# A change to a kernel

A Trainium2 kernel in raw Bass. Each change is traced through the code before it is run; then its result is given, and at the end why.

## The inputs

From the reference program:

~~~python
kernel_name = 'mk_seq_postln_d1_jaxref_r8_83b021'
~~~

The reference program's inputs, by name, type and shape:

~~~text
L0_attn_embeddings: float32 [8, 512, 128]
L0_attn_W_Q: float32 [128, 128]
L0_attn_W_K: float32 [128, 128]
L0_attn_W_V: float32 [128, 128]
L0_ffn_gate_w: float32 [128, 8]
L0_ffn_gate_b: float32 [8]
L0_ffn_w1: float32 [8, 128, 512]
L0_ffn_b1: float32 [8, 512]
L0_ffn_w2: float32 [8, 512, 128]
L0_ffn_b2: float32 [8, 128]
L0_ffn_ln_g: float32 [128]
L0_ffn_ln_b: float32 [128]
~~~

## The kernel

This version passes the check below. Parts that the changes do not touch are left out, as marked.

~~~python
from contextlib import ExitStack
import concourse.bass as bass
from concourse import mybir
F32 = mybir.dt.float32
F16 = mybir.dt.float16
BF16 = mybir.dt.bfloat16
I32 = mybir.dt.int32
U32 = mybir.dt.uint32
U8 = mybir.dt.uint8
ALU = mybir.AluOpType
ACT = mybir.ActivationFunctionType
AX = mybir.AxisListType
P = 128
GROUPS = (5, 3)
# ... lines 15 to 21 stand in the diff
MASKED = -1e30
RSQRT_MAGIC = float(0x5F3759DF)
def moe_block(nc, emb, W_Q, W_K, W_V, gate_w, gate_b, w1, b1, w2, b2, ln_g, ln_b, out):
    B, S, D = emb.shape
    E, _, F = w1.shape
    TB = S // P
    NT = B * TB
    N = NT * P
    FC = F // P
    TOPK = 2
    SCALE = float(D) ** -0.5
    G = len(GROUPS)
    assert D == P and TB == 4 and sum(GROUPS) == B and E == 8 and G == 2
    group_b0 = [sum(GROUPS[:g]) for g in range(G)]
    group_tiles = [nb * TB * TOPK + E - 1 for nb in GROUPS]
# ... lines 37 to 40 left out
    J = sum(group_tiles)
    MOST_TILES = max(group_tiles)
    BODIES = -(-J // UNROLL)
    LAST = J - (BODIES - 1) * UNROLL
    BOUND = group_first[1] // UNROLL
    BLOCKS = 2 * E - 1
    ROW = D + 2
    GATE, BACK = D, D + 1
# ... lines 49 to 51 left out
    with ctx:
        def sb(name, shape, dt=F32):
            return ctx.enter_context(nc.sbuf_tensor(name, shape, dt))
        def sem(name):
            return ctx.enter_context(nc.semaphore(name))
# ... lines 57 to 59 left out
        before = sb("before", [P, P], F16)
# ... lines 61 to 78 left out
        negmax = sb("negmax", [P, NT])
        rowsum = sb("rowsum", [P, NT])
# ... lines 81 to 87 left out
        rows = sb("rows", [P, TOPK, NT, ROW])
        gw = sb("gw", [P, E])
        gb = sb("gb", [P, E])
        lng = sb("lng", [P, D])
        lnb = sb("lnb", [P, D])
        logits = sb("logits", [P, TB, E])
        top = sb("top", [P, TB, E])
# ... lines 95 to 101 stand in the diff
        place = sb("place", [P, TB * E])
        picked_place = sb("picked_place", [P, TOPK, TB * E])
        slot_f = sb("slot_f", [P, TOPK * TB])
        slot_of = sb("slot_of", [P, B, TOPK * TB], U32)
        count = sb("count", [1, E])
# ... lines 107 to 111 left out
        skipped = sb("skipped", [1, MOST_TILES, E])
        passed_n = sb("passed_n", [1, MOST_TILES])
        skipped_n = sb("skipped_n", [1, MOST_TILES])
        pad_at = sb("pad_at", [1, G, E], I32)
# ... lines 116 to 121 stand in the diff
        b1_rows = sb("b1_rows", [E * FC, P])
        b1_cols = sb("b1_cols", [P, E * FC])
        bias_f = sb("bias_f", [LO + E, D])
# ... lines 125 to 131 stand in the diff
        h = sb("h", [P, RING, F])
        y = sb("y", [P, UNROLL, D])
        SETS = []
        for g, nb in enumerate(GROUPS):
            t0, m = group_b0[g] * TB, nb * TB // 2
            SETS += [(t0, t0 + m, g), (t0 + m, t0 + 2 * m, g)]
        pair = sb("pair", [P, TOPK, NT, D])
        sum_stats = sb("sum_stats", [P, NT, 6])
        sum_moments = sb("sum_moments", [P, NT, 2])
        sum_var, sum_tmp = sb("sum_var", [P, NT]), sb("sum_tmp", [P, NT])
        sum_rstd, sum_shift = sb("sum_rstd", [P, NT]), sb("sum_shift", [P, NT])
# ... lines 143 to 149 stand in the diff
        w_loaded = sem("w_loaded")
        gate_loaded, b1_loaded = sem("gate_loaded"), sem("b1_loaded")
        small_loaded = sem("small_loaded")
        x_loaded = [sem(f"x_loaded{b}") for b in range(B)]
        ew_loaded = sem("ew_loaded")
# ... lines 155 to 164 left out
        rstd_ready, rows_copied = sem("rstd_ready"), [sem(f"rows_copied{b}") for b in range(B)]
        logits_psum, logits_read = sem("logits_psum"), sem("logits_read")
        gap_ready, egap_ready = sem("gap_ready"), sem("egap_ready")
        both_ready = sem("both_ready")
        route_psum, route_read = sem("route_psum"), sem("route_read")
        dispatch_ready, numbers_ready = sem("dispatch_ready"), sem("numbers_ready")
        dispatched = [sem(f"dispatched{g}") for g in range(G)]
        padded_out = [sem(f"padded_out{g}") for g in range(G)]
        emptied = sem("emptied")
        bias_loaded, bias_ready = sem("bias_loaded"), sem("bias_ready")
# ... lines 175 to 181 stand in the diff
        y_returned = [sem(f"y_returned{s}") for s in range(UNROLL)]
        pair_loaded = [sem(f"pair_loaded{n}") for n in range(len(SETS))]
        added = [sem(f"added{n}") for n in range(len(SETS))]
        x1_ready = sem("x1_ready")
        moments_ready = [sem(f"moments_ready{n}") for n in range(len(SETS))]
# ... lines 187 to 193 stand in the diff
        def xn(t):
            return rows[:, 0, t, 0:D]
        def returns_of(g):
            end = group_first[g] + group_tiles[g]
            return [16 * len(range(s, end, UNROLL)) for s in range(UNROLL)]
        LOAD_AT = group_first[1] + 8
        ADD_AT = group_first[1] + 3
        FINAL_AT = group_first[1] + 8
        UNITS_A_TILE = 2
        EARLY_TILES, LATE_TILES = (SETS[n][1] - SETS[n][0] for n in (0, 2))
        LATE_ACT = LATE_TILES // 4 * 2
        NORM_AT = ((0, 0, FINAL_AT + 6), (1, 0, FINAL_AT + 11), (0, 1, FINAL_AT + 17))
        @block.sync
        def _(sp):
            emb_t = emb.rearrange("b (t p) d -> b p t d", p=P)
            def load_x(b):
                sp.dma_start(x[:, b * TB:(b + 1) * TB, :], emb_t[b]).then_inc(x_loaded[b], 16)
            def copy_rows(b):
                tiles = slice(b * TB, (b + 1) * TB)
                sp.wait_ge(xn_ready, b + 1)
                sp.dma_start(rows[:, 1, tiles, 0:D], rows[:, 0, tiles, 0:D]).then_inc(rows_copied[b], 16)
            def fill_pads(g, e, at):
                sp.dma_start(slots[bass.ds(at, P), :], empty[:, g * BLOCKS + e, :]).then_inc(padded_out[g], 16)
            def pad_rows(g):
                _, at = nc.values_load_multi_w_load_instructions(
                    pad_at[0:1, g, :], engines=[mybir.EngineType.SP], min_val=0, max_val=SLOTS - P,
                    skip_runtime_bounds_check_because="a region has room for a tile behind its last row")
                return at
            def tile_rows(first, n):
                _, at = nc.values_load_multi_w_load_instructions(
# ... lines 224 to 243 stand in the diff
            sp.dma_start(wv[:], W_V).then_inc(w_loaded, 16)
            load_x(1)
            sp.dma_start(b1_rows[:], b1.rearrange("e (c p) -> (e c) p", p=P)).then_inc(b1_loaded, 16)
            sp.dma_start(gw[:], gate_w).then_inc(gate_loaded, 16)
            sp.dma_start(gb[:], gate_b.rearrange("(a e) -> a e", a=1).broadcast_to([P, E])).then_inc(gate_loaded, 16)
            load_x(2)
            for r in (0, LO):
                sp.dma_start(bias_f[r:r + E, :], b2).then_inc(bias_loaded, 16)
            for b in range(3, B):
                load_x(b)
# ... lines 254 to 259 stand in the diff
            for g in range(G):
                first = region_0[g] + region[g] * E
                sp.dma_start(slots[first:first + (E - 1) * P, :].rearrange("(j p) w -> p j w", p=P),
                             empty[:, g * BLOCKS + E:(g + 1) * BLOCKS, :]).then_inc(emptied, 16)
            for b in range(group_b0[1]):
                copy_rows(b)
            copy_rows(group_b0[1])
# ... lines 267 to 274 stand in the diff
            sp.wait_ge(dispatched[0], 16 * TOPK * GROUPS[0] * TB)
            sp.wait_ge(padded_out[0], 16 * E)
            sp.wait_ge(emptied, 16 * G)
            for s, at in enumerate(tile_rows(0, UNROLL)):
                load_slots(s, at)
            copy_rows(rest[-1])
# ... lines 281 to 293 stand in the diff
                    load_slots(s, at[s])
                    if isinstance(i, int):
                        for n, (t0, t1, g) in enumerate(SETS):
                            if g == 0 and j == LOAD_AT + 2 * n:
                                if n == 0:
                                    for r, done in enumerate(returns_of(0)):
                                        sp.wait_ge(y_returned[r], done)
                                load_pair(n)
            with sp.Fori(1, BOUND - 1) as i:
                body(i)
            sp.wait_ge(numbers_ready, 2)
            for e, at in enumerate(pad_rows(1)):
                fill_pads(1, e, at)
            for i in range(BOUND - 1, BODIES):
                body(i)
            for r, done in enumerate(returns_of(1)):
                sp.wait_ge(y_returned[r], done)
# ... lines 311 to 314 left out
            for n, (t0, t1, _) in enumerate(SETS):
                sp.wait_ge(res_ready[n], (t1 - t0) // 2)
                sp.dma_start(out_p[:, t0:t1, :], pair[:, 1, t0:t1, :]).then_inc(stored, 16)
            sp.wait_ge(stored, 16 * len(SETS))
        @block.tensor
        def _(pe):
# ... lines 321 to 327 left out
            def project_g(b):
                pe.wait_ge(xT_ready, b + 1)
                nc.tensor.matmul(A0[:], mqk[:], xT[:], start=True, stop=True).then_inc(g_psum, 1)
# ... lines 331 to 370 left out
            def transpose_xn(b):
                pe.wait_ge(xn_ready, b + 1)
                if b:
                    pe.wait_ge(logits_read, b)
                    pe.wait_ge(route_read, b)
                else:
                    pe.wait_ge(b1_ready, 1)
                for t in range(TB):
                    m = nc.tensor.transpose(A1[:, t * P:(t + 1) * P], xn(b * TB + t), ident[:])
                m.then_inc(xnT_psum, 1)
            def gate(b):
                pe.wait_ge(xnT_ready, b + 1)
                if b == 0:
                    pe.wait_ge(gate_loaded, 32)
                for t in range(TB):
                    m = nc.tensor.matmul(A1[:, t * E:(t + 1) * E], xnT[:, t * P:(t + 1) * P], gw[:], start=True, stop=True)
                m.then_inc(logits_psum, 1)
            def prefix_sums(b):
                pe.wait_ge(both_ready, b + 1)
                where = prefix_psum
                nc.tensor.matmul(where, before[:], both[:, b % 2, :, :].rearrange("p t e -> p (t e)"), start=True, stop=False)
                for t in range(TB):
                    m = nc.tensor.matmul(where[:, (t + 1) * E:].rearrange("p (t e) -> p t e", e=E), ones_h[:],
                                         both[:, b % 2, t:t + 1, :].broadcast_to([P, TB - t, E]),
                                         start=False, stop=(t == TB - 1))
                m.then_inc(route_psum, 1)
            def step(b):
# ... lines 398 to 413 left out
                if b < B - 1:
                    scores(b + 1)
                if b:
                    gate(b - 1)
            pe.wait_ge(const_ready, FIRST_CONST)
            pe.wait_ge(w_loaded, 48)
            nc.tensor.transpose(A1[:, 0:P], wq[:], ident[:])
            nc.tensor.transpose(A1[:, P:2 * P], wk[:], ident[:]).then_inc(wT_psum, 1)
            transpose_x(0)
            pe.wait_ge(wT_ready, 1)
            nc.tensor.matmul(A1[:, 2 * P:3 * P], wqkT[:, 0:P], wqkT[:, P:2 * P], start=True, stop=True).then_inc(m_psum, 1)
            pe.wait_ge(m_ready, 1)
            project_g(0)
            project_v(0)
            scores(0)
            pe.wait_ge(b1_loaded, 16)
# ... lines 430 to 439 stand in the diff
            pe.wait_ge(v_ready, B)
            pe.wait_ge(pT_ready, B * UNITS)
            pe.wait_ge(attn_read, B)
            def transpose_slots(i, s):
                pe.wait_ge(slot_loaded[s], i * 16 + 16)
                if not isinstance(i, int) or i or s > 1:
                    pe.wait_ge(slotT_ready, i * UNROLL + (s - 1))
                nc.tensor.transpose(psT[s % 2][:, 0:P], slot_x[:, s, 0:D], ident[:]).then_inc(slotT_psum, 1)
            def one_hot(e):
# ... lines 449 to 458 stand in the diff
                if not isinstance(j, int) or j > 1:
                    pe.wait_ge(y_ready, j - 1)
                o = psY[s % 2][:, 0:D]
                nc.tensor.matmul(o, one_hot(e), bias[:], start=True, stop=False)
                for c in range(FC):
                    w2_c = w2_all[:].bitcast(U8)[:, 4 * c * D:][:, bass.ds(e[0], 4 * D)].bitcast(F32)
                    m = nc.tensor.matmul(o, h[:, s % RING, c * P:(c + 1) * P], w2_c, start=False, stop=(c == FC - 1))
                m.then_inc(y_psum, 1)
            def expert_numbers(first, n):
                _, e = nc.values_load_multi_w_load_instructions(expert_of[0:1, bass.ds(first, n)],
                                                                engines=[mybir.EngineType.PE], min_val=0, max_val=E - 1,
                                                                skip_runtime_bounds_check_because="table_link() computes 0 .. E - 1")
                return [(pe.snap(k * (4 * FC * D)), pe.snap(k * (2 * P))) for k in e]
            def body(i, first=False, last=False):
                tiles = LAST if last else UNROLL
                e = expert_numbers(i * UNROLL, tiles + LAG)
                for s in range(tiles):
                    if s + AHEAD < tiles:
# ... lines 477 to 488 stand in the diff
            body(0, first=True)
            with pe.Fori(1, BOUND) as i:
                body(i)
            pe.wait_ge(numbers_ready, 2)
            with pe.Fori(BOUND, BODIES - 1) as i:
                body(i)
            body(BODIES - 1, last=True)
            e = expert_numbers(J, LAG)
            for s in range(LAG):
                contract(J - LAG + s, (J - LAG + s) % UNROLL, e[s])
        @block.scalar
        def _(act):
            def copy_g(b):
                act.wait_ge(g_psum, b + 1)
                nc.scalar.activation(gT[:], A0[:], ACT.Copy).then_inc(g_ready, 1)
            def copy_v(b):
                act.wait_ge(v_psum, b + 1)
                nc.scalar.activation(v[:].rearrange("p t d -> p (t d)"), A0[:], ACT.Copy).then_inc(v_ready, 1)
            def copy_xnT(b):
                act.wait_ge(xnT_psum, b + 1)
                nc.scalar.activation(xnT[:], A1[:], ACT.Copy).then_inc(xnT_ready, 1)
            def copy_probsT(b, u):
                act.wait_ge(pT_psum, b * UNITS + (u + 1))
                a, n = OFF[UNIT[u][0]], OFF[UNIT[u][-1] + 1] - OFF[UNIT[u][0]]
                nc.scalar.activation(probsT[:, a:a + n], (T0, T1, T0)[u][:, 0:n], ACT.Copy).then_inc(pT_ready, 1)
            def normalise_x(b):
                act.wait_ge(rstd_ready, b + 1)
                for t in range(TB):
                    m = nc.scalar.activation(xn(b * TB + t), z[:, t, :], ACT.Identity, bias=shift[:, t:t + 1], scale=rstd[:, t:t + 1])
                m.then_inc(xn_ready, 1)
            def exponentials(b):
                for u in range(UNITS):
                    act.wait_ge(negmax_ready, b * UNITS + (u + 1))
                    for i in UNIT[u]:
                        col = slice(b * TB + i, b * TB + i + 1)
                        m = nc.scalar.activation(probs[:, OFF[i]:OFF[i + 1]], score[i], ACT.Exp,
                                                 bias=negmax[:, col], accum_out=rowsum[:, col])
                    m.then_inc(probs_ready, 1)
# ... lines 527 to 536 stand in the diff
                copy_probsT(b, 0)
                copy_probsT(b, 1)
# ... lines 539 to 545 stand in the diff
                if b < B - 1:
                    copy_v(b + 1)
                if b:
                    copy_xnT(b - 1)
                if b < B - 1:
                    exponentials(b + 1)
            act.wait_ge(ones_ready, 1)
            nc.scalar.activation(egap[:, 0:1], ones[:, 0:1], ACT.Exp)
            act.wait_ge(wT_psum, 1)
            nc.scalar.activation(wqkT[:], A1[:, 0:2 * P], ACT.Copy).then_inc(wT_ready, 1)
            act.wait_ge(m_psum, 1)
            nc.scalar.activation(mqk[:], A1[:, 2 * P:3 * P], ACT.Copy, scale=SCALE).then_inc(m_ready, 1)
            copy_xT(0)
            copy_g(0)
            copy_v(0)
# ... lines 561 to 579 stand in the diff
                t0 = SETS[n][0]
                act.wait_ge(moments_ready[n], second + 1)
                for t in range(t0 + first, t0 + end, 2):
                    for k in (t, t + 1):
# ... lines 584 to 603 stand in the diff
                body(i, last=(i == BODIES - 1))
            for n, second, at in NORM_AT:
                done = max(0, min(2 * (J - at), EARLY_TILES))
                if done < EARLY_TILES:
                    normalise(n, second, done, EARLY_TILES)
            normalise(1, 1, 0, EARLY_TILES)
            normalise(2, 0, 0, LATE_TILES)
            normalise(3, 0, 0, LATE_TILES)
            normalise(2, 1, 0, LATE_TILES)
            normalise(3, 1, 0, LATE_ACT)
        @block.vector
        def _(dve):
# ... lines 616 to 622 left out
            def residual(b):
                dve.wait_ge(attn_psum, b + 1)
                vec.reciprocal(rinv[:], rowsum[:, b * TB:(b + 1) * TB])
                dve.drain()
# ... lines 627 to 647 left out
            def norm_and_choose(b, norm=True, choose=True):
# ... lines 649 to 654 left out
                if choose:
                    dve.wait_ge(logits_psum, b)
                    vec.tensor_tensor(logits[:], A1[:, 0:TB * E].rearrange("p (t e) -> p t e", t=TB),
                                      gb[:].rearrange("p (a e) -> p a e", a=1).broadcast_to([P, TB, E]), ALU.add).then_inc(logits_read, 1)
                dve.drain()
# ... lines 660 to 665 left out
                dve.drain()
# ... lines 667 to 673 left out
                dve.drain()
# ... lines 675 to 681 left out
                if norm:
                    dve.drain()
                    rsqrt_step(1, rstd[:], var[:], square[:])
                if choose:
                    if not norm:
                        dve.drain()
                    vec.tensor_tensor(both[:, buf, 0:TB, :], chosen[:, buf, 0, :, :], chosen[:, buf, 1, :, :], ALU.add).then_inc(both_ready, 1)
                if norm:
                    for i in range(2, 8):
                        dve.drain()
                        rsqrt_step(i, rstd[:], var[:], square[:])
                    dve.drain()
                    vec.scalar_tensor_tensor(out=shift[:].rearrange("p (t a) -> p t a", a=1), in0=moments[:, :, 0:1], scalar=-1.0,
                                             in1=rstd[:].rearrange("p (t a) -> p t a", a=1), op0=ALU.mult, op1=ALU.mult).then_inc(rstd_ready, 1)
            ROUTE_LINKS = 4
            def route_link(b, q):
                g = 0 if b < group_b0[1] else 1
                tiles, buf = slice(b * TB, (b + 1) * TB), b % 2
                so_far = first_place[:, g, :] if b == group_b0[g] else running[:, buf, :]
                if q == 0:
                    dve.wait_ge(route_psum, b + 1)
                    vec.tensor_tensor(place[:].rearrange("p (t e) -> p t e", e=E),
                                      prefix_psum[:, 0:TB * E].rearrange("p (t e) -> p t e", e=E),
                                      so_far.rearrange("p (a e) -> p a e", a=1).broadcast_to([P, TB, E]), ALU.add)
                    vec.tensor_tensor(running[:, 1 - buf, :], prefix_psum[:, TB * E:], so_far, ALU.add).then_inc(route_read, 1)
# ... lines 707 to 720 stand in the diff
                done = running[0:1, (group_b0[g] + GROUPS[g]) % 2, :]
                by_tile = "p (a e) -> p a e"
                if q == 0:
                    vec.tensor_tensor(count[:], done, first_place[0:1, g, :], ALU.subtract)
                    vec.tensor_copy(pad_at[:, g, :], done)
                elif q == 1:
                    vec.tensor_scalar(padded_i[:], count[:], float(P - 1), None, ALU.add)
                elif q == 2:
                    vec.tensor_scalar(padded_i[:], padded_i[:], -P, None, ALU.bitwise_and)
                elif q == 3:
                    vec.tensor_copy(padded[:], padded_i[:])
                elif q == 4:
                    vec.tensor_tensor_scan(ends[:], ones[0:1, :], padded[:], 0.0, ALU.mult, ALU.add)
                    vec.tensor_scalar(skip[:], padded[:], -1.0, float(region[g]), ALU.mult, ALU.add)
                elif q == 5:
                    vec.tensor_tensor(passed[:, 0:nt, :],
                                      tile_start[:, 0:nt].rearrange("p (t a) -> p t a", a=1).broadcast_to([1, nt, E]),
                                      ends[:].rearrange(by_tile, a=1).broadcast_to([1, nt, E]), ALU.is_ge)
                elif q == 6:
                    vec.tensor_reduce(passed_n[:, 0:nt], passed[:, 0:nt, :], AX.X, ALU.add)
                    vec.tensor_tensor(skipped[:, 0:nt, :], passed[:, 0:nt, :],
                                      skip[:].rearrange(by_tile, a=1).broadcast_to([1, nt, E]), ALU.mult)
                else:
                    vec.tensor_scalar(expert_of[:, LAG + j0:LAG + j0 + nt], passed_n[:, 0:nt], float(E - 1), None, ALU.min)
                    vec.tensor_reduce(skipped_n[:, 0:nt], skipped[:, 0:nt, :], AX.X, ALU.add)
                    dve.drain()
                    vec.tensor_tensor(row_of[:, j0:j0 + nt], skipped_n[:, 0:nt], tile_row[:, g, 0:nt], ALU.add).then_inc(numbers_ready, 1)
            def step(b):
                if b > 1:
                    for q in range(ROUTE_LINKS):
                        route_link(b - 2, q)
                        dve.drain()
                    if b - 2 == group_b0[1] - 1:
                        for q in range(TABLE_LINKS):
                            table_link(0, q)
                            dve.drain()
# ... lines 757 to 760 left out
            def split_biases():
                dve.wait_ge(bias_loaded, 32)
                low = slice(LO, LO + E)
                vec.tensor_scalar(bias_f[low, :], bias_f[low, :], BSCALE, None, ALU.mult).then_inc(bias_ready, 1)
                vec.tensor_scalar(bias[0:E, :], bias_f[0:E, :], BSCALE, None, ALU.mult).then_inc(bias_ready, 1)
# ... lines 766 to 774 left out
            vec.tensor_copy(b1_cols[:], A1[:, 0:E * FC]).then_inc(b1_ready, 1)
            step(0)
            dve.wait_ge(gate_loaded, 32)
            dve.wait_ge(const_ready, NCONST)
            step(1)
# ... lines 780 to 790 stand in the diff
                vec.tensor_copy(slot_back[:, bass.ds(j, 1)], slot_x[:, s % UNROLL, BACK:ROW])
            def weigh(i, s):
                dve.wait_ge(y_psum, i * UNROLL + (s + 1))
                if not isinstance(i, int) or i:
                    dve.wait_ge(y_returned[s], i * 16)
                vec.tensor_scalar(y[:, s, :], psY[s % 2][:, 0:D], slot_x[:, s, GATE:GATE + 1], None, ALU.mult).then_inc(y_ready, 1)
            def set_stats(n, first, end):
                t0 = SETS[n][0]
                for t in range(t0 + first, t0 + end):
                    vec.bn_stats(sum_stats[:, t, :], pair[:, 0, t, :])
            def set_moments(n):
                t0, t1, _ = SETS[n]
                for t in range(t0, t1):
                    vec.bn_aggr(sum_moments[:, t, :], sum_stats[:, t, :])
            def set_rstd(n, third):
                t0, t1, _ = SETS[n]
                rstd_, var_, tmp_ = sum_rstd[:, t0:t1], sum_var[:, t0:t1], sum_tmp[:, t0:t1]
                one = "p (t a) -> p t a"
                if third == 0:
                    vec.tensor_scalar(var_.rearrange(one, a=1), sum_moments[:, t0:t1, 1:2], EPS, None, ALU.add)
                    dve.drain()
                for q in ((0, 1), (2, 3, 4), (5, 6, 7))[third]:
                    rsqrt_step(q, rstd_, var_, tmp_)
                    dve.drain()
                if third == 2:
                    vec.scalar_tensor_tensor(out=sum_shift[:, t0:t1].rearrange(one, a=1), in0=sum_moments[:, t0:t1, 0:1],
                                             scalar=-1.0, in1=sum_rstd[:, t0:t1].rearrange(one, a=1),
                                             op0=ALU.mult, op1=ALU.mult).then_inc(moments_ready[n], 1)
            def times_ln_g(n, first, end):
                t0 = SETS[n][0]
                z_ = pair[:, 1, t0 + first:t0 + end, :]
                vec.tensor_tensor(z_, z_, lng[:].rearrange("p (a d) -> p a d", a=1).broadcast_to([P, end - first, D]), ALU.mult)
            def plus_residual(n, first, end):
                t0 = SETS[n][0]
                tiles = slice(t0 + first, t0 + end)
                vec.tensor_tensor(pair[:, 0, tiles, :], pair[:, 1, tiles, :], rows[:, 0, tiles, 0:D], ALU.add)
            HEAD, REST = 9, 13
            EARLY_UNITS = 2 * (HEAD + REST)
            def early_unit(u):
                second = u >= 2 * HEAD
                n, q = divmod(u - 2 * HEAD, REST) if second else divmod(u, HEAD)
                half = EARLY_TILES // 2
                dve.drain()
                if second and q < 4:
                    first, end = ((0, half), (half, EARLY_TILES))[q % 2]
# ... lines 836 to 853 left out
            def moments_of(n):
                set_stats(n, 0, LATE_TILES)
                dve.drain()
                set_moments(n)
                dve.drain()
                for third in range(3):
                    set_rstd(n, third)
            def gain_and_residual(n):
                dve.wait_ge(normed[n], LATE_TILES // 2)
                times_ln_g(n, 0, LATE_TILES)
                dve.drain()
                plus_residual(n, 0, LATE_TILES)
                dve.drain()
            def late_sets():
                dve.drain()
                dve.wait_ge(pair_loaded[2], 16 * TOPK)
                t0, t1, _ = SETS[2]
                vec.tensor_tensor(pair[:, 0, t0:t1, :], pair[:, 0, t0:t1, :], pair[:, 1, t0:t1, :], ALU.add)
                dve.drain()
# ... lines 873 to 880 left out
                dve.drain()
                t0, t1, _ = SETS[3]
                for t in range(t0 + LATE_ACT, t1):
                    m = vec.tensor_scalar(pair[:, 1, t, :], pair[:, 0, t, :], sum_rstd[:, t:t + 1], sum_shift[:, t:t + 1],
                                          ALU.mult, ALU.add)
                m.then_inc(res_ready[3], (LATE_TILES - LATE_ACT) // 2)
            def body(i, first=False, last=False):
                for s in range(LAST if last else UNROLL):
                    if not last or s + AHEAD < LAST:
                        copy_slots(i * UNROLL + s + AHEAD, s + AHEAD)
                    if s >= LAG:
# ... lines 892 to 902 stand in the diff
                    if isinstance(i, int):
                        for k in range(UNITS_A_TILE):
                            u = (i * UNROLL + s - FINAL_AT) * UNITS_A_TILE + k
                            if 0 <= u < EARLY_UNITS:
# ... lines 907 to 912 stand in the diff
                body(i)
            for i in range(BOUND, BODIES):
                body(i, last=(i == BODIES - 1))
            for j in range(J - LAG, J):
                weigh(j // UNROLL, j % UNROLL)
# ... lines 918 to 921 left out
        def _(pool):
            made = sem("made")
            paused = sem("paused")
            g_ = nc.gpsimd
            g_.memset(ident[:], 0.0).then_inc(made, 1)
            g_.memset(mask[:], 0.0).then_inc(made, 1)
            pool.wait_ge(made, 2)
            g_.affine_select(out=ident[:], in_=ident[:], compare_op=ALU.not_equal, fill=1.0, base=0,
                             pattern=[[-1, P]], channel_multiplier=1).then_inc(const_ready, 1)
            g_.affine_select(out=mask[:], in_=mask[:], compare_op=ALU.is_ge, fill=MASKED, base=0,
                             pattern=[[-1, P]], channel_multiplier=1).then_inc(const_ready, 1)
            g_.memset(before[:], 1.0).then_inc(const_ready, 1)
            pool.wait_ge(const_ready, 3)
            g_.tensor_copy(ident_b[:], ident[:]).then_inc(const_ready, 1)
            g_.affine_select(out=before[:], in_=before[:], compare_op=ALU.is_gt, fill=0.0, base=0,
                             pattern=[[1, P]], channel_multiplier=-1).then_inc(const_ready, 1)
            g_.memset(ones_h[:], 1.0).then_inc(const_ready, 1)
            small = dict(channel_multiplier=0, allow_small_or_imprecise_dtypes=True)
            g_.iota(expert_id[:], [[1, E]], base=0, **small).then_inc(const_ready, 1)
            g_.iota(tile_start[:], [[P, MOST_TILES]], base=0, **small).then_inc(const_ready, 1)
            for k in range(G):
# ... lines 943 to 950 stand in the diff
            g_.memset(by_expert[:], 0.0).then_inc(made, 1)
            pool.wait_ge(made, 6)
            g_.iota(empty[:, :, BACK], [[P, G * BLOCKS]], base=TOPK * N, channel_multiplier=1,
                    allow_small_or_imprecise_dtypes=True).then_inc(const_ready, 1)
            hot = by_expert[:].rearrange("p (e m) -> p e m", e=E)
            g_.affine_select(out=hot, in_=hot, compare_op=ALU.not_equal, fill=1.0 / BSCALE, base=0,
                             pattern=[[-1, E], [0, P]], channel_multiplier=1).then_inc(made, 1)
            pool.wait_ge(made, 7)
            g_.affine_select(out=hot, in_=hot, compare_op=ALU.not_equal, fill=1.0 / BSCALE, base=-LO,
                             pattern=[[-1, E], [0, P]], channel_multiplier=1).then_inc(const_ready, 1)
            def dispatch(b, t):
                for k in range(TOPK):
                    g_.memset(pause_out[:], 0.0).then_inc(paused, 1)
                    pool.wait_ge(paused, (b * TB + t) * TOPK + k + 1)
                    c = k * TB + t
                    g_.indirect_dma_start(slots, bass.IndirectOffsetOnAxis(ap=slot_of[:, b, c:c + 1], axis=0),
                                          rows[:, k, b * TB + t, :], None).then_inc(dispatched[0 if b < group_b0[1] else 1], 16)
            def give_back(j):
                pool.wait_ge(y_ready, j + 1)
                g_.indirect_dma_start(returned, bass.IndirectOffsetOnAxis(ap=slot_back[:, j:j + 1], axis=0),
                                      y[:, j % UNROLL, :], None).then_inc(y_returned[j % UNROLL], 16)
            def add_ln_b(g):
                pool.wait_ge(dispatched[g], 16 * TOPK * GROUPS[g] * TB)
# ... lines 974 to 977 left out
            def add_pair(n):
                t0, t1, _ = SETS[n]
                pool.wait_ge(pair_loaded[n], 16 * TOPK)
                g_.tensor_tensor(pair[:, 0, t0:t1, :], pair[:, 0, t0:t1, :], pair[:, 1, t0:t1, :], ALU.add).then_inc(added[n], 1)
            for b in range(B - 2):
                pool.wait_ge(dispatch_ready, b + 1)
# ... lines 984 to 988 left out
            for b in range(B - 2, B):
                pool.wait_ge(dispatch_ready, b + 1)
# ... lines 991 to 1023 left out
~~~

## The check

Each version is built for the chip and then run in the instruction-level simulator with its race detector on. The run must end, and the outputs must be finite and agree with the reference within bounds. A version can fail by a data race, a semaphore race, a deadlock, NaN or inf, wrong values, a read of memory that it has not written, or a refusal by the build. The simulator fills memory that was never written with NaN and refuses most reads of bytes that still belong to an earlier tile.

## Change 1, to the kernel above

~~~diff
--- before.py
+++ after.py
@@ -15,7 +15,7 @@
 UNROLL = 8
 LAG = 3
 AHEAD = 2
-PAUSE = 480
+PAUSE = 200
 TEMPERATURE = 0.9
 EPS = 1e-5
 BSCALE = 64.0
@@ -95,7 +95,6 @@
         topi = sb("topi", [P, TB, E], U32)
         gap = sb("gap", [P, NT])
         egap = sb("egap", [P, NT])
-        p1 = sb("p1", [P, TB])
         chosen = sb("chosen", [P, 2, TOPK, TB, E], F16)
         both = sb("both", [P, 2, TB + 1, E], F16)
         running = sb("running", [P, 2, E])
@@ -116,6 +115,7 @@
         expert_of = sb("expert_of", [1, LAG + J + 2], I32)
         row_of = sb("row_of", [1, J], I32)
         empty = sb("empty", [P, G * BLOCKS, ROW])
+        w1_all = sb("w1_all", [P, E, F])
         w2_all = sb("w2_all", [P, E * FC * D])
         by_expert = sb("by_expert", [P, E * P], F16)
         LO = 32
@@ -125,7 +125,7 @@
         bias_t = sb("bias_t", [LO + E, D], F16)
         bias = sb("bias", [P, D], F16)
         RING = 4
-        w1_now = sb("w1_now", [P, UNROLL, F])
+        w1_now = sb("w1_now", [P, RING, F])
         slot_x = sb("slot_x", [P, UNROLL, ROW])
         slot_back = sb("slot_back", [P, J], U32)
         slot_xT = sb("slot_xT", [P, RING, P])
@@ -143,7 +143,7 @@
         bank = [ctx.enter_context(nc.psum_tensor(f"bank{i}", [P, 512], F32)) for i in range(8)]
         A0, A1, S01, S2, S3, T0, T1, O = bank
         score = [S01[:, 0:P], S01[:, P:3 * P], S2[:, 0:3 * P], S3[:, 0:4 * P]]
-        psT, psH, psY = (A0, O), (S01, S2, S3, A1), (T0, T1)
+        psT, psH, psY = (A0, O), (S01, S2, S3, S01, S2, S3, S01, S2), (T0, T1)
         prefix_psum = A1[:, P:P + (TB + 1) * E]
         const_ready = sem("const_ready")
         ones_ready = sem("ones_ready")
@@ -175,7 +175,7 @@
         b1_psum, b1_ready = sem("b1_psum"), sem("b1_ready")
         slot_loaded = [sem(f"slot_loaded{s}") for s in range(UNROLL)]
         wait_held = sem("wait_held")
-        w1_loaded = [sem(f"w1_loaded{s}") for s in range(UNROLL)]
+        w1_ready = sem("w1_ready")
         slotT_psum, slotT_ready = sem("slotT_psum"), sem("slotT_ready")
         h_psum, h_ready = sem("h_psum"), sem("h_ready")
         y_psum, y_ready = sem("y_psum"), sem("y_ready")
@@ -187,7 +187,7 @@
         normed = [sem(f"normed{n}") for n in range(len(SETS))]
         res_ready = [sem(f"res_ready{n}") for n in range(len(SETS))]
         stored = sem("stored")
-        NCONST, FIRST_CONST = 15, 4
+        NCONST, FIRST_CONST = 14 + len(SETS), 4
         UNITS = 3
         UNIT = [(0, 1), (2,), (3,)]
         block = ctx.enter_context(nc.Block())
@@ -224,20 +224,13 @@
                     row_of[0:1, bass.ds(first, n)], engines=[mybir.EngineType.SP], min_val=0, max_val=SLOTS - P,
                     skip_runtime_bounds_check_because="table_link() computes a tile's first row")
                 return at
-            def tile_experts(first, n):
-                _, e = nc.values_load_multi_w_load_instructions(
-                    expert_of[0:1, bass.ds(LAG + first, n)], engines=[mybir.EngineType.SP], min_val=0, max_val=E - 1,
-                    skip_runtime_bounds_check_because="table_link() computes 0 .. E - 1")
-                return e
-            def load_w1(s, e):
-                sp.dma_start(w1_now[:, s, :], w1[bass.ds(e, 1)].rearrange("a p f -> (a p) f")).then_inc(w1_loaded[s], 16)
             def load_slots(s, at):
                 sp.dma_start(slot_x[:, s, :], slots[bass.ds(at, P), :]).then_inc(slot_loaded[s], 16)
             def load_pair(n):
                 t0, t1, _ = SETS[n]
                 for k in range(TOPK):
                     sp.dma_start(pair[:, k, t0:t1, :],
-                                 returned[k * N + t0 * P:k * N + t1 * P, :].rearrange("(t p) d -> p t d", p=P)).then_inc(pair_loaded[n], 16)
+                                 returned[k * N + t0 * P:k * N + t1 * P, :].rearrange("(p t) d -> p t d", p=P)).then_inc(pair_loaded[n], 16)
             load_x(0)
             sp.dma_start(wq[:], W_Q).then_inc(w_loaded, 16)
             sp.dma_start(wk[:], W_K).then_inc(w_loaded, 16)
@@ -254,6 +247,7 @@
             for row, src in ((lng, ln_g), (lnb, ln_b)):
                 sp.dma_start(row[:], src.rearrange("(a e) -> a e", a=1).broadcast_to([P, D])).then_inc(small_loaded, 16)
             for e in range(E):
+                sp.dma_start(w1_all[:, e, :], w1[e]).then_inc(ew_loaded, 16)
                 sp.dma_start(w2_all[:, e * FC * D:(e + 1) * FC * D].rearrange("p (c d) -> p c d", c=FC),
                              w2[e].rearrange("(c p) d -> p c d", p=P)).then_inc(ew_loaded, 16)
             sp.wait_ge(const_ready, NCONST)
@@ -267,8 +261,6 @@
             sp.wait_ge(numbers_ready, 1)
             for e, at in enumerate(pad_rows(0)):
                 fill_pads(0, e, at)
-            for s, e in enumerate(tile_experts(0, UNROLL)):
-                load_w1(s, e)
             rest = list(range(group_b0[1] + 1, B))
             for b in rest[:-1]:
                 copy_rows(b)
@@ -281,13 +273,11 @@
             def body(i, pads=False):
                 if isinstance(i, int) and i == BOUND:
                     sp.wait_ge(numbers_ready, 2)
-                tiles = LAST if isinstance(i, int) and i == BODIES - 1 else UNROLL
-                at, e = tile_rows(i * UNROLL, tiles), tile_experts(i * UNROLL, tiles)
+                at = tile_rows(i * UNROLL, LAST if isinstance(i, int) and i == BODIES - 1 else UNROLL)
                 for s in range(len(at)):
                     j = i * UNROLL + s
                     sp.wait_ge(y_ready, j - (UNROLL - 1))
                     sp.sem_inc(wait_held, 1)
-                    load_w1(s, e[s])
                     if isinstance(i, int) and j == group_first[1]:
                         sp.wait_ge(dispatched[1], 16 * TOPK * GROUPS[1] * TB)
                         sp.wait_ge(padded_out[1], 16 * E)
@@ -430,10 +420,7 @@
             nc.tensor.transpose(A1[:, 0:E * FC], b1_rows[:], ident[0:E * FC, 0:E * FC]).then_inc(b1_psum, 1)
             for b in range(B):
                 step(b)
-            prefix_sums(B - 2)
-            transpose_xn(B - 1)
-            gate(B - 1)
-            pe.wait_ge(ew_loaded, 16 * E)
+            pe.wait_ge(ew_loaded, 16 * 2 * E)
             pe.wait_ge(const_ready, NCONST)
             pe.wait_ge(bias_ready, 5)
             pe.wait_ge(numbers_ready, 1)
@@ -449,10 +436,12 @@
                 return by_expert[:].bitcast(U8)[:, bass.ds(e[1], 2 * P)].bitcast(F16)
             def expand(i, s):
                 pe.wait_ge(slotT_ready, i * UNROLL + (s + 1))
-                pe.wait_ge(w1_loaded[s], i * 16 + 16)
+                pe.wait_ge(w1_ready, i * UNROLL + (s + 1))
+                if not isinstance(i, int) or i or s > 1:
+                    pe.wait_ge(h_ready, i * UNROLL + (s - 1))
                 for c in range(FC):
-                    o, cols = psH[s % RING][:, c * P:(c + 1) * P], slice(c * P, (c + 1) * P)
-                    m = nc.tensor.matmul(o, w1_now[:, s, cols], slot_xT[:, s % RING, :], start=True, stop=True)
+                    o, cols = psH[s][:, c * P:(c + 1) * P], slice(c * P, (c + 1) * P)
+                    m = nc.tensor.matmul(o, w1_now[:, s % RING, cols], slot_xT[:, s % RING, :], start=True, stop=True)
                 m.then_inc(h_psum, 1)
             def contract(j, s, e):
                 pe.wait_ge(h_ready, j + 1)
@@ -477,12 +466,16 @@
                         transpose_slots(i, s + AHEAD)
                     elif not last:
                         transpose_slots(i + 1, s + AHEAD - UNROLL)
-                    if first and s == LAG:
-                        pe.wait_ge(route_read, B)
                     if not first or s >= LAG:
                         contract(i * UNROLL + s - LAG, (s - LAG) % UNROLL, e[s])
                     expand(i, s)
+                    if first and s == 0:
+                        prefix_sums(B - 2)
                     if first and s == 1:
+                        transpose_xn(B - 1)
+                    if first and s == 2:
+                        gate(B - 1)
+                    if first and s == 4:
                         prefix_sums(B - 1)
             for s in range(AHEAD):
                 transpose_slots(0, s)
@@ -527,10 +520,10 @@
             def copy_xT(b):
                 act.wait_ge(xT_psum, b + 1)
                 nc.scalar.activation(xT[:], A0[:], ACT.Copy).then_inc(xT_ready, 1)
-            def gate_exp(b):
+            def gate_tanh(b):
                 tiles = slice(b * TB, (b + 1) * TB)
                 act.wait_ge(gap_ready, b + 1)
-                nc.scalar.activation(egap[:, tiles], gap[:, tiles], ACT.Exp, scale=1.0 / TEMPERATURE).then_inc(egap_ready, 1)
+                nc.scalar.activation(egap[:, tiles], gap[:, tiles], ACT.Tanh, scale=0.5 / TEMPERATURE).then_inc(egap_ready, 1)
             def step(b):
                 if b < B - 1:
                     copy_xT(b + 1)
@@ -539,7 +532,7 @@
                 if b < B - 1:
                     copy_g(b + 1)
                 if b > 1:
-                    gate_exp(b - 2)
+                    gate_tanh(b - 2)
                 copy_probsT(b, 2)
                 if b:
                     normalise_x(b - 1)
@@ -561,19 +554,19 @@
             exponentials(0)
             for b in range(B):
                 step(b)
-            normalise_x(B - 1)
-            copy_xnT(B - 1)
-            gate_exp(B - 2)
             def expert_numbers(first, n):
                 _, e = nc.values_load_multi_w_load_instructions(expert_of[0:1, bass.ds(first, n)],
                                                                 engines=[mybir.EngineType.Activation], min_val=0, max_val=E - 1,
                                                                 skip_runtime_bounds_check_because="table_link() computes 0 .. E - 1")
                 return e
+            def take_w1(s, e):
+                nc.scalar.activation(w1_now[:, s % RING, :], w1_all[:, bass.ds(e, 1), :].rearrange("p a f -> p (a f)"),
+                                     ACT.Copy).then_inc(w1_ready, 1)
             def gelu(j, s, first):
                 act.wait_ge(h_psum, j + 1)
                 for c in range(FC):
                     cols = slice(c * P, (c + 1) * P)
-                    m = nc.scalar.activation(h[:, s % RING, cols], psH[s % RING][:, cols], ACT.Gelu,
+                    m = nc.scalar.activation(h[:, s % RING, cols], psH[s][:, cols], ACT.Gelu,
                                              bias=b1_cols[:, c:][:, bass.ds(first, 1)])
                 m.then_inc(h_ready, 1)
             def normalise(n, second, first, end):
@@ -584,20 +577,32 @@
                         m = nc.scalar.activation(pair[:, 1, k, :], pair[:, 0, k, :], ACT.Identity,
                                                  bias=sum_shift[:, k:k + 1], scale=sum_rstd[:, k:k + 1])
                     m.then_inc(res_ready[n] if second else normed[n], 1)
-            def body(i, last=False):
+            def body(i, first=False, last=False):
                 tiles = LAST if last else UNROLL
-                e = expert_numbers(i * UNROLL + LAG, tiles)
+                n = tiles if last else tiles + AHEAD
+                e = expert_numbers(i * UNROLL + LAG, n)
                 for s in range(tiles):
+                    if s + AHEAD < n:
+                        take_w1(s + AHEAD, e[s + AHEAD])
                     gelu(i * UNROLL + s, s, act.snap(e[s] * FC))
+                    if first and s == 1:
+                        copy_xnT(B - 1)
+                    if first and s == 3:
+                        gate_tanh(B - 1)
                     if isinstance(i, int):
-                        for n, second, at in NORM_AT:
+                        for k, second, at in NORM_AT:
                             if 0 <= 2 * (i * UNROLL + s - at) < EARLY_TILES:
-                                normalise(n, second, 2 * (i * UNROLL + s - at), 2 * (i * UNROLL + s - at) + 2)
+                                normalise(k, second, 2 * (i * UNROLL + s - at), 2 * (i * UNROLL + s - at) + 2)
+            act.wait_ge(ew_loaded, 16 * 2 * E)
             act.wait_ge(b1_ready, 1)
             act.wait_ge(numbers_ready, 1)
-            gate_exp(B - 1)
+            for s, e in enumerate(expert_numbers(LAG, AHEAD)):
+                take_w1(s, e)
+            normalise_x(B - 1)
+            gate_tanh(B - 2)
             nc.scalar.activation(unused[:], ones[:, 0:1], ACT.Gelu)
-            with act.Fori(0, BOUND - 1) as i:
+            body(0, first=True)
+            with act.Fori(1, BOUND - 1) as i:
                 body(i)
             act.wait_ge(numbers_ready, 2)
             for i in range(BOUND - 1, BODIES):
@@ -707,14 +712,13 @@
                 elif q == 1:
                     vec.tensor_tensor(picked_place[:], place[:].rearrange("p (a m) -> p a m", a=1).broadcast_to([P, TOPK, TB * E]),
                                       chosen[:, buf, :, :, :].rearrange("p k t e -> p k (t e)"), ALU.mult)
-                    dve.wait_ge(egap_ready, b + 1)
-                    vec.tensor_scalar(p1[:], egap[:, tiles], 1.0, None, ALU.add)
                 elif q == 2:
                     vec.tensor_reduce(slot_f[:], picked_place[:].rearrange("p k (t e) -> p (k t) e", e=E), AX.X, ALU.add)
-                    vec.reciprocal(rows[:, 0, tiles, GATE], p1[:])
+                    dve.wait_ge(egap_ready, b + 1)
+                    vec.tensor_scalar(rows[:, 0, tiles, GATE], egap[:, tiles], -0.5, 0.5, ALU.mult, ALU.add)
                 else:
                     vec.tensor_copy(slot_of[:, b, :], slot_f[:])
-                    vec.tensor_tensor(rows[:, 1, tiles, GATE], rows[:, 0, tiles, GATE], egap[:, tiles], ALU.mult).then_inc(dispatch_ready, 1)
+                    vec.tensor_scalar(rows[:, 1, tiles, GATE], egap[:, tiles], 0.5, 0.5, ALU.mult, ALU.add).then_inc(dispatch_ready, 1)
             TABLE_LINKS = 8
             def table_link(g, q):
                 nt, j0 = group_tiles[g], group_first[g]
@@ -780,11 +784,6 @@
             split_biases()
             for b in range(2, B):
                 step(b)
-            for q in range(ROUTE_LINKS):
-                dve.drain()
-                route_link(B - 2, q)
-            norm_and_choose(B, norm=False)
-            dve.drain()
             def copy_slots(j, s):
                 dve.wait_ge(slotT_psum, j + 1)
                 vec.tensor_copy(slot_xT[:, s % RING, :], psT[s % 2][:, 0:P]).then_inc(slotT_ready, 1)
@@ -892,11 +891,12 @@
                         weigh(i, s - LAG)
                     elif not first:
                         weigh(i - 1, s - LAG + UNROLL)
-                    if first:
-                        for q in (2 * s - 4, 2 * s - 3):
-                            if 0 <= q < ROUTE_LINKS:
-                                dve.drain()
-                                route_link(B - 1, q)
+                    if first and s == 2:
+                        norm_and_choose(B, norm=False)
+                    if first and s in (5, 6):
+                        for q in (2 * s - 10, 2 * s - 9):
+                            dve.drain()
+                            route_link(B - 1, q)
                     if isinstance(i, int) and i == 1:
                         dve.drain()
                         table_link(1, s)
@@ -907,6 +907,9 @@
                                 early_unit(u)
             for s in range(AHEAD):
                 copy_slots(s, s)
+            for q in range(ROUTE_LINKS):
+                dve.drain()
+                route_link(B - 2, q)
             body(0, first=True)
             body(1)
             with dve.Fori(2, BOUND) as i:
@@ -943,8 +946,9 @@
                 g_.iota(first_place[:, k, :], [[region[k], E]], base=region_0[k], **small).then_inc(const_ready if k else made, 1)
             for k in range(G):
                 g_.iota(tile_row[:, k, :], [[P, MOST_TILES]], base=region_0[k], **small).then_inc(const_ready if k else made, 1)
-            g_.iota(rows[:, :, :, BACK], [[N, TOPK], [P, NT]], base=0, channel_multiplier=1,
-                    allow_small_or_imprecise_dtypes=True).then_inc(const_ready, 1)
+            for t0, t1, _ in SETS:
+                g_.iota(rows[:, :, t0:t1, BACK], [[N, TOPK], [1, t1 - t0]], base=t0 * P, channel_multiplier=t1 - t0,
+                        allow_small_or_imprecise_dtypes=True).then_inc(const_ready, 1)
             g_.memset(expert_of[:], 0).then_inc(const_ready, 1)
             g_.memset(bias[:], 0.0).then_inc(const_ready, 1)
             g_.memset(empty[:], 0.0).then_inc(made, 1)
~~~

### Trace

1. The diff in order.
 - PAUSE goes 480 to 200 (width of `pause_out`, presumably). `p1` is removed.
 - `w1_all` [P, E, F] is added. `w1_now` shrinks from UNROLL to RING slots.
 - psH becomes an eight-entry tuple over S01, S2, S3. `w1_loaded[s]` becomes `w1_ready`.
 - NCONST becomes 14 + 4 = 18.
 - SP loses the per-tile w1 load, `load_pair` uses `(p t) d`, and w1 is loaded whole on `ew_loaded`.
 - PE moves `prefix_sums(B - 2)`, `transpose_xn(B - 1)` and `gate(B - 1)` into body 0, and `expand` gains an h_ready wait.
 - ACT gets `take_w1`, tanh gating, and a peeled body 0.
 - DVE moves route_link(B-2) and norm_and_choose(B) later.
 - Pool splits the BACK iota into four.

2. Space. E=8, D=128; F = FC*128, and a psH bank of 512 fp32 gives FC ≤ 4. If F=512, `w1_all` is 16 KiB per partition, `w1_now` falls from 16 to 8 KiB, and `p1` frees 16 bytes. Net growth is about 8 KiB minus any pause_out saving. The total cannot be formed because sizes at lines 57 to 87 are left out. Large ones are rows 2*32*130*4 = 33,280, pair 32,768, empty 30*130*4 = 15,600, w2_all 16,384 and x 16,384: below 208 KiB, and likely still so with the others.

3. NCONST. Before: const_ready from ident, mask, before (3), ident_b, before, ones_h (6), expert_id, tile_start (8), first_place k=1 (9), tile_row k=1 (10), BACK (11), expert_of (12), bias (13), empty BACK (14), by_expert (15). That gives 15. Now BACK contributes 4: 18 = 14 + 4. The `made` count is untouched: ident, mask, first_place 0, tile_row 0, empty memset, by_expert = 6. It closes.

4. BACK values. For set (t0,t1), row (p,t) gets k*N + t0*P + p*(t1-t0) + (t-t0). `load_pair` reads rows k*N+t0*P onward as `(p t)`, so partition p, tile t reads p*m + (t-t0). They match, and within a set the map is one to one. `plus_residual` uses rows[:,0,t] at the same (p,t), so out keeps its layout. Does fp32 hold the values? The largest is 2N = 8192. Sets are 10,10,6,6 tiles, covering 32.

5. Gate. Old: p1 = egap+1, w0 = 1/(1+e^x), w1 = e^x/(1+e^x) with x = gap/T. tanh(x/2) = (e^x-1)/(e^x+1). w0 = 0.5 - 0.5 tanh(x/2) and w1 = 0.5 + 0.5 tanh(x/2). Both equal the old forms. egap is read in q=2 after the wait and again in q=3. The Trainium skill's ScalarE page puts tanh in the exp set.

6. PE start. `transpose_slots(0,0)` and `(0,1)` use psT = A0, O. The wait xn_ready ≥ B is no longer needed there; the earlier waits v_ready, pT_ready and attn_read B cover A0 and O. psY = T0, T1 first used at s=3. psH uses S01, S2, S3, whose probabilities were read before the pT transposes. A1 is no longer in psH, so A1 is free for the routing work.

7. numbers_ready 1 on DVE comes from table_link(0) in step(b) with b-2 = 4, so b=6, needing route_link(4). PE has executed prefix_sums up to the step-loop's limit; `prefix_sums(B-2)` previously followed the loop. B=8: prefix_sums(6) now sits after expand(0,0).

8. Body 0 cross-engine walk. PE: transpose_slots(0,0),(0,1), then s=0: transpose_slots(0,2), which waits slotT_ready ≥ 1; then expand(0,0), waiting slotT_ready 1 and w1_ready 1. DVE: copy_slots(0), copy_slots(1), then route_link(6), which waits route_psum ≥ 7, posted by prefix_sums(6) after expand(0,0). slotT_ready is already 2, so PE proceeds: transpose 2 needs 1, and expand needs w1_ready.
 ACT: take_w1 twice precedes normalise_x(7), then gate_tanh(6) waits gap_ready 7. normalise_x(7) waits rstd_ready 8, from DVE's norm_and_choose(7+1?) in the loop or the left-out tail. `norm_and_choose(B, norm=False)` waits logits_psum ≥ 8, so norm for batch 7 belongs to an earlier call. Batch b's residual and norm in step(7) issue rstd_ready 8, and its choose part concerns batch 6, giving gap_ready 7.

9. Continue. prefix_sums(6) waits both_ready ≥ 7, from that same choose. route_link(6) q=2 waits egap_ready 7, from gate_tanh(6), which has what it needs. PE s=1: transpose_slots(0,3) waits slotT_ready 2; expand(0,1) waits slotT_ready 2 and w1_ready 2; then transpose_xn(7) waits xn_ready 8, logits_read 7, route_read 7 (route_link(6) q=0).
 PE s=2: transpose_slots(0,4) needs slotT_ready 3, so DVE copy_slots(2) in body 0 s=0, which needs slotT_psum 3, already posted. expand(0,2) needs slotT_ready 3, w1_ready 3, h_ready 1. ACT body 0 s=0: take_w1(2), gelu(0) waits h_psum 1. Then gate(7) waits xnT_ready 8: copy_xnT(7) on ACT after gelu(1), which needs h_psum 2 and xnT_psum 8, both posted.
 DVE: s=1 copies tile 3; s=2 copies tile 4 (slotT_psum 5, posted before gate), then norm_and_choose(8) waits logits_psum 8 from gate(7). No cycle.

10. PE s=3: transpose_slots(5) needs slotT_ready 4; contract(0) waits h_ready 1; expand(0,3) needs h_ready 2 and w1_ready 4. ACT take_w1(3) at s=1 and gelu(1) posted. ACT s=2: take_w1(4), gelu(2) needs h_psum 3. s=3: take_w1(5), gelu(3), then gate_tanh(7) waits gap_ready 8, posted by DVE at s=2. DVE s=3 copies tile 5 then weigh(0). PE s=4: expand(4), then prefix_sums(7) waits both_ready 8, posted. DVE s=5 route_link(7) q=0,1, s=6 q=2,3. Before this, s=4 and s=5 copy tiles 6 and 7: slotT_psum 7 and 8. PE's transposes 6 and 7 come at s=4, s=5; transpose 7 needs slotT_ready 6. weigh(2) at DVE s=5 needs y_psum 3, from PE s=5 contract(2). No loop.

11. w1_now ring. take_w1(j+2) overwrites slot (j+2)%4, read last by expand(j-2). take_w1(j+2) precedes gelu(j), after gelu(j-1) waited h_psum ≥ j, which covers expand(j-2) having finished. Within the PE the skill's tensor page says matmuls complete in order. For j=8, s=0: take_w1(s=2), slot 2, held tile 6, and gelu(7) had waited. The lookahead across bodies: s=6,7 takes s=8,9 with %4 = 0,1 and e[8], e[9] for tiles of the next body. Order: body i takes 2..9, body i+1 takes 10.. with s=2. Count w1_ready: j+1 at tile j. In the last body n = tiles, so takes stop at LAST; total is J. J = (20*2+7)+(12*2+7) = 47+31 = 78, BODIES = 10, LAST = 6, BOUND = 47//8 = 5.

12. Does expert_numbers read unavailable table entries? ACT body i reads expert_of[8i+3 .. 8i+12], tiles 8i to 8i+9. The group 1 entries start at tile 47. Fori(1, 4) ends at body 3: tiles 24 to 33. Body 4 reads 32 to 41 after numbers_ready 2. Body 9 reads 6, no lookahead. But body 8 reads tiles 64 to 73: index 76 of size 83. In range. Tile 47 lies in body 5, read after the wait.

13. psH reuse. Tile s uses bank pattern 0,1,2,0,1,2,0,1 then tile 8 uses bank 0. The distance from tile 7 (bank 1) to 8 (bank 0) is fine; tile 6 is bank 0, distance 2. expand(j) waits h_ready ≥ j-1, so gelu(j-2) has finished. Tile 8 over tile 6: h_ready 7 required; the wait is i*8+s-1 = 7. Tile 9 (bank 1) over tile 7: needs h_ready 8; wait is 8. Same-bank overlap of PE on tile j with ACT gelu(j-1): tile 7 bank 1, tile 8 bank 0. Different. It closes.

14. h ring: gelu(j) overwrites slot j%4, read by contract(j-4). It waits h_psum ≥ j+1, and expand(j) follows contract(j-3). slot_xT: copy(j+2) overwrites slot (j-2)%4; it waits slotT_psum j+3, from transpose(j+2), issued after expand(j-1). Both close.

15. Prefix PSUM in A1 against A1 writers: transpose_xn(7) writes all of A1 after route_read 7 and logits_read 7. gate(7) writes columns 0:32 after xnT_ready 8. prefix_sums(7) writes columns 128 on; does DVE read A1 at that time? It waits both_ready 8, after the logits read. On a wait-based view the logits read precedes gap and both. DVE route q=0 waits route_psum 8.
 For prefix_sums(6): A1 holds gate(6) logits, and both_ready 7 follows their read. xnT_ready 7 precedes gate(6).

16. DVE buffers with the later order. route_link(6) uses chosen[:,0], running[:,0]; norm_and_choose(8) writes buf for batch 7, which is 1. route_link(5) was in step(7), before. route_link(7) follows route_link(6). gap/egap columns are per batch. The read of rows GATE by Pool dispatch is on `dispatch_ready`. No conflict.

17. ACT `normalise_x(7)` writes rows[:,0,28:32,0:D]; SP copy_rows waits xn_ready. z and shift have no later writer, since batch 7 is the last. SP's `copy_rows(rest[-1])` waits xn_ready 8, posted before ACT needs anything from the slots: take_w1 needs only numbers_ready 1 and ew_loaded. No cycle. ACT writes w1_now only after ew_loaded 256 = 16*2*8, matching.

18. Reads of `row_of` and y_ready on SP: `y_ready ≥ j-7`, slot_x reuse, unchanged. `wait_held` increments stay. With w1 loads removed, does anything else depend on them? expand waits only w1_ready.

19. PAUSE. `g_.memset(pause_out[:], 0.0)` before each `indirect_dma_start` of `dispatch`, with a `paused` wait: a delay only. Whether it protects DMA ring capacity is not shown. Its lines are spacing, not ordering, and dispatch itself waits `dispatch_ready`.

20. The early BACK iota writes: four disjoint tile ranges, read by dispatch only; the DMA of rows takes columns 0:D. Pool's own dispatch order comes after `dispatch_ready`, from DVE after NCONST wait before step(1). That covers 18.

21. Forecast. Nothing printed leads to a fault. The riskiest new access is take_w1 into the four-slot `w1_now`, closed by gelu's `act.wait_ge(h_psum, j + 1)`. Remaining doubt lies in left-out lines. The version is expected to pass.

Verdict before the run: it passes the check (chance of passing: 77 in 100).

### Result

The version passed the check.

## Why change 1 passed

A near version deadlocked:

~~~text
DeadlockException: Deadlock detected!
simulate(): machine quiescent with 11 timeline(s) still parked — deadlock:
  Core 0: PE waits for ACT, ACT waits for PE.
  The program has branches, so an instruction said to be still to come may never run.
  Core 0: PE is stuck at I-1493 (EventSemaphore, just before kernel.py:444): w1_ready (Sem171) is 3 and must be >= 4. ACT I-3096 (Activation, kernel.py:563) would add 1, but comes 46 instructions after I-7298, where ACT is stuck; 13 more instructions would add to it.
[cut]
~~~

From that version to this one:

~~~diff
--- before.py
+++ after.py
@@ -591,7 +591,7 @@
                         gate_tanh(B - 1)
                     if isinstance(i, int):
-                        for n, second, at in NORM_AT:
+                        for k, second, at in NORM_AT:
                             if 0 <= 2 * (i * UNROLL + s - at) < EARLY_TILES:
-                                normalise(n, second, 2 * (i * UNROLL + s - at), 2 * (i * UNROLL + s - at) + 2)
+                                normalise(k, second, 2 * (i * UNROLL + s - at), 2 * (i * UNROLL + s - at) + 2)
             act.wait_ge(ew_loaded, 16 * 2 * E)
             act.wait_ge(b1_ready, 1)
~~~

The weak place is the count behind `if s + AHEAD < n:` in ACT's `body`. With `n = tiles if last else tiles + AHEAD`, body 0 has n = 10, so `take_w1` runs at every one of its eight tiles. At s = 1 it takes tile 3 before `gelu` of tile 1. PE's `expand` of tile 3 can then meet `w1_ready` >= 4.

The line that keeps n at 10 is `for k, second, at in NORM_AT:`. The near version wrote `for n, second, at in NORM_AT:` in the same Python function. `body(0, first=True)` passes an int, so that loop runs at s = 0. Its last entry, `(0, 1, FINAL_AT + 17)`, leaves n = 0, and 1 + 2 < 0 is false, so tile 3 is never taken in body 0. Two takes before the body and one at s = 0 make 3.

The message agrees: `w1_ready` is 3 and must be >= 4. The next increment lies beyond the instruction where ACT is stuck. That is likely `gelu` of tile 3, waiting `h_psum` >= 4 from the stalled `expand`; the message does not name ACT's wait. The deciding rule comes from the code: a Python loop target rebinds the function's local, and the trip test reads it afterwards.

The trace in hindsight. The forecast was right. Steps 9 to 11 decided it: the walk of body 0 and the recount of takes, 2 + 9*8 + 4 = 78 = J. Step 4 has one wrong figure, without effect: the largest `BACK` value in `rows` is 2N - 1 = 8191, not 8192, and fp32 holds either exactly. Steps 9 to 11 took n as fixed through the body; none tested whether the `NORM_AT` loop rebinds it, though the renamed target stood in the diff, so the real danger was passed over unseen. Step 8 guessed the source of `rstd_ready` 8 ("norm_and_choose(7+1?) in the loop or the left-out tail"), and step 2's space verdict leaned on buffers left out. Step 19 left open whether the shorter pause matters; the run settles it for the simulator only, and on the chip it is not run.

To carry over. When a builder function gains a local that bounds lookahead production, check that no inner loop in it reuses that name, and count the increments over the first body whose index is a Python int.
